# A change to a kernel

A Trainium2 kernel in raw Bass. Each change is traced through the code before it is run; then its result is given, and at the end why.

## The inputs

The reference program's inputs, by name, type and shape:

~~~text
L0_attn_x: float32 [2, 512, 256]
L0_attn_Wqkv: float32 [768, 256]
L0_attn_bqkv: float32 [768]
L0_attn_Wout: float32 [256, 256]
L0_attn_bout: float32 [256]
L0_ffn_router_w: float32 [8, 256]
L0_ffn_w_gate_up: float32 [8, 256, 1024]
L0_ffn_w_down: float32 [8, 512, 256]
L0_ffn_shared_gate_up: float32 [256, 1024]
L0_ffn_shared_down: float32 [512, 256]
~~~

## The kernel

This version passes the check below. Parts that the changes do not touch are left out, as marked.

~~~python
from contextlib import ExitStack
import concourse.bass as bass
from concourse import mybir
ALU = mybir.AluOpType
ACT = mybir.ActivationFunctionType
AX = mybir.AxisListType
F32 = mybir.dt.float32
F32R = mybir.dt.float32r
BF16 = mybir.dt.bfloat16
U32 = mybir.dt.uint32
PE_ENGINE = mybir.EngineType.PE
P = 128
# ... lines 13 to 31 stand in the diff
    NT = NB * S // P
    TB = S // P
    KC = D // P
    E, _, F2 = w_gate_up.shape
    F = F2 // 2
    FC = F // P
    SLOTS = NT + E - 1
    NG = 4
# ... lines 40 to 42 left out
    with ctx:
        def sem(name):
            return ctx.enter_context(nc.semaphore(name))
        BASE = 16512
        KB = 1024
        def at(name, shape, dt, offset):
            return nc.alloc_sbuf_tensor_at(name, shape, dt, offset=BASE + offset)
        x_sb = at("x_sb", [P, NT, D], F32, 0)
# ... lines 51 to 57 stand in the diff
        sgu_raw = at("sgu_raw", [P, KC, F2], F32, 32 * KB)
        sgu_lo = at("sgu_lo", [P, KC, F2], F32R, 32 * KB)
        sdn_raw = at("sdn_raw", [P, FC, D], F32, 40 * KB)
        sdn_lo = at("sdn_lo", [P, FC, D], F32R, 40 * KB)
# ... lines 62 to 68 left out
        v_sb = at("v_sb", [P, NT, H, 32], F32, 96 * KB)
        pT = at("pT", [P, 5, 1024], F32, 112 * KB)
        oT_sb = at("oT_sb", [P, 2, S], F32, 132 * KB)
        ysh_sb = at("ysh_sb", [P, NT, D], F32, 96 * KB)
# ... lines 73 to 99 left out
        ident = little("ident", [P, P], F32, 4)
# ... lines 101 to 118 left out
        lt_b = little("lt_b", [P, P], BF16, 2)
        ones_b = little("ones_b", [P, P], BF16, 2)
        logits = little("logits", [P, NT, E], F32, 4)
        top = little("top", [P, NT], F32, 4)
        hit = little("hit", [P, NT, E], F32, 4)
        onehot = little("onehot", [P, NT, E], F32, 4)
        onehot_b = little("onehot_b", [P, NT, E], BF16, 2)
        first = little("first", [P, NT], F32, 4)
        gate = little("gate", [P, NT], F32, 4)
# ... lines 128 to 137 left out
        pos_u = little("pos_u", [P, NT], U32, 4)
# ... lines 139 to 142 left out
        ps = ctx.enter_context(nc.psum_tensor("ps", [P, 8, 512], F32))
        st_ps = [ps[:, 2 * i:2 * i + 2, :] for i in range(2)]
        m_ps = [ps[:, 4 + i, :] for i in range(2)]
        o_ps = ps[:, 6, :]
        t_ps = ps[:, 7, :]
        xs_dram = nc.dram_tensor("xs_dram", (SLOTS * P, D), F32).ap()
        y_dram = nc.dram_tensor("y_dram", (SLOTS * P, D), F32).ap()
# ... lines 150 to 152 left out
        bo_loaded = sem("bo_loaded")
        wgu_loaded = sem("wgu_loaded")
# ... lines 155 to 158 left out
        dve_step = sem("dve_step")
# ... lines 160 to 162 left out
        var_ready = sem("var_ready")
        rstd_ready = sem("rstd_ready")
        norm_ready = sem("norm_ready")
# ... lines 166 to 169 left out
        m_reduced = sem("m_reduced")
        mT_filled = sem("mT_filled")
        mT_act = sem("mT_act")
        mT_dve = sem("mT_dve")
        max_placed = sem("max_placed")
        st_filled = sem("st_filled")
        exp_done = sem("exp_done")
        causal_done = sem("causal_done")
        pv_done = sem("pv_done")
        oT_copied = sem("oT_copied")
        o_filled = sem("o_filled")
        o_normed = sem("o_normed")
        sh_hi = sem("sh_hi")
        sh_lo = sem("sh_lo")
        post_filled = sem("post_filled")
        post_act = sem("post_act")
        post_dve = sem("post_dve")
        hT_hi_ready = sem("hT_hi_ready")
        hT_lo_ready = sem("hT_lo_ready")
        onehot_ready = sem("onehot_ready")
        top_ready = sem("top_ready")
        gate_ready = sem("gate_ready")
# ... lines 192 to 197 left out
        y_gathered = [sem(f"y_gathered{t}") for t in range(NT)]
# ... lines 199 to 201 left out
        for b in range(NB):
            prep_units += [(f"X{b}{kc}", "AD") for kc in range(KC)]
            prep_units += [(f"QK{b}{mt}", "AD") for mt in range(4)]
            prep_units += [(f"V{b}{i}", "D") for i in range(2)]
# ... lines 206 to 223 stand in the diff
                post_units += [(f"g{s + 1}", "A")]
            post_units += [(f"ht{s}", "D")]
            if s + 2 < SLOTS:
                post_units += [(f"xt{s + 2}", "A")]
# ... lines 228 to 235 stand in the diff
                    ([0, 2], 1), ([1, 3], 1), ([0, 2, 1, 3], 0)]
        def st_plan(u):
# ... lines 238 to 242 left out
        def pt_place(j, kt):
            for u in range(5):
                for j2, kt2, i, c in st_plan(u):
                    if (j2, kt2) == (j, kt):
                        return u, 512 * i + c
# ... lines 248 to 252 left out
        def _(sp):
# ... lines 254 to 256 left out
            sp.wait_ge(zero_ready, 1)
            sp.dma_start(xs_dram.rearrange("(s p) d -> p s d", p=P),
                         zero_sb[:, :].unsqueeze(1).to_broadcast([P, SLOTS, D])).then_inc(slots_zeroed, 16)
            sp.wait_ge(prep_filled, len(prep_units))
            sp.wait_ge(prep_dve, prep.emptied("SK17", "D"))
# ... lines 262 to 275 stand in the diff
                sp.wait_ge(mT_dve, g + 1)
                for par in range(2):
                    for row, src in ((48, mT_hi), (49, mT_lo)):
                        r = 64 * par + row
                        dst = q_op[b][r:r + 1, 2 * gi:2 * gi + 2, :].bitcast(F32)
# ... lines 281 to 297 stand in the diff
                    sp.wait_ge(post_filled, post.filled(f"xt{s - 3}"))
                sp.dma_start(xin[:, s % 3, :], xs_dram[s * P:s * P + P, :]).then_inc(xin_loaded[s % 3], 16)
            for s in range(3):
                load_slots(s)
            for s in range(SLOTS):
                if s + 3 < SLOTS:
                    load_slots(s + 3)
                sp.wait_ge(post_act, post.emptied(f"dn{s}", "A"))
                sp.dma_start(y_dram[s * P:s * P + P, :], ysl[:, s % 2, :]).then_inc(y_stored[s % 2], 16)
            for t in range(NT):
                b, i = divmod(t, TB)
                sp.wait_ge(final_ready, t + 1)
                sp.dma_start(out[b, i * P:i * P + P, :], x_sb[:, t, :]).then_inc(out_stored, 16)
            sp.wait_ge(out_stored, 16 * NT)
        @block.gpsimd
        def _(pool):
            steps = 0
            def step(ins):
                nonlocal steps
                steps += 1
                ins.then_inc(pool_step, 1)
# ... lines 319 to 321 left out
            pool.wait_ge(pool_step, steps)
            step(pool.affine_select(out=ident[:, :], in_=ident[:, :], compare_op=ALU.not_equal, fill=1.0,
# ... lines 324 to 333 stand in the diff
            step(pool.memset(k_rows[:, :], 1.0))
            step(pool.memset(v_sb[:, :, :, 16:32], 1.0))
# ... lines 336 to 349 left out
            for r in (48, 49):
                pool.wait_ge(pool_step, steps)
                step(pool.affine_select(out=k_ones[:, :], in_=k_ones[:, :], compare_op=ALU.not_equal, fill=1.0,
# ... lines 353 to 359 stand in the diff
                    view = pT[:, u, :].rearrange("p (i c) -> p i c", i=2)[:, :, 0:P]
                    pattern = [[0, 2], [1, P]]
                elif u < 4:
                    view = pT[:, u, :].rearrange("p (i c) -> p i c", i=2)[:, :, 0:2 * P]
# ... lines 364 to 369 left out
            def shared_lo(n):
                for c in n:
# ... lines 372 to 377 left out
                    pool.tensor_tensor(o, r, h.bitcast(F32), ALU.subtract).then_inc(sh_lo, 1)
            for g in range(GROUPS):
                for u in range(5):
# ... lines 381 to 388 stand in the diff
            step(pool.memset(ones_b[:, :], 1.0))
            step(pool.memset(ones_e[:, :], 1.0))
            step(pool.iota(desc[:, :], [[-1, E]], base=E, channel_multiplier=0, allow_small_or_imprecise_dtypes=True))
            step(pool.iota(thr[:, :], [[P, E]], base=0, channel_multiplier=0, allow_small_or_imprecise_dtypes=True))
            step(pool.iota(slot_no[:, :], [[1, 16]], base=0, channel_multiplier=0, allow_small_or_imprecise_dtypes=True))
# ... lines 394 to 416 stand in the diff
            act.dma_start(wout_raw[:, :, :], Wout.rearrange("(r p) d -> p r d", p=P)).then_inc(w_loaded, 16)
# ... lines 418 to 420 left out
            def prep_unit(name, out_ap, in_ap, **kw):
                act.wait_ge(prep_filled, prep.filled(name))
# ... lines 423 to 427 left out
            act.wait_ge(prep_filled, prep.filled("RW"))
            act.activation(bqk[:, :], ps[:, prep.bank("RW"), KC * E:KC * E + 4], ACT.Copy).then_inc(bias_loaded, 1)
            prep_unit("RW", rwT_hi[:, :, :].rearrange("p k n -> p (k n)"), ps[:, prep.bank("RW"), 0:KC * E])
            act.wait_ge(bias_loaded, 17)
            for b in range(NB):
# ... lines 433 to 437 left out
                for p in range(8):
                    if p % 2 == 0:
                        prep_unit(f"SQ{b}{p}", q_op[b][:, p, :], ps[:, prep.bank(f"SQ{b}{p}"), :])
                    prep_unit(f"SK{b}{p}", k_op[b][0][:, p, :], ps[:, prep.bank(f"SK{b}{p}"), :],
                              bias=k_ones[:, 0:1], scale=k_rows[:, 0:1])
            def exps(g, u):
# ... lines 444 to 454 stand in the diff
            def max_hi(g):
                act.wait_ge(mT_filled, g + 1)
                if g >= 1:
                    act.wait_ge(max_placed, 64 * g)
                act.activation(mT_hi[:, :], t_ps[0:16, 0:P], ACT.Copy, scale=-1.0).then_inc(mT_act, 1)
            def shared_hi(cs):
                for c in cs:
                    act.wait_ge(shared_loaded, 32)
                    if c < 4:
                        k, half = divmod(c, 2)
                        o, r = (w[:, k, 512 * half:512 * half + 512] for w in (sgu_hi, sgu_raw))
# ... lines 466 to 493 stand in the diff
                act.wait_ge(post_dve, post.emptied(f"U{b}{ft}", "D"))
# ... lines 495 to 518 stand in the diff
                post_unit(f"xt{s}", xinT[:, s % 2, :, :].rearrange("p k t -> p (k t)"),
                          ps[:, post.bank(f"xt{s}"), 0:KC * P])
            def slot_silu(s):
                if s >= 2:
                    act.wait_ge(post_dve, post.emptied(f"u{s - 2}", "D"))
                else:
                    act.wait_ge(post_dve, post.emptied(f"U1{FC - 2 + s}", "D"))
# ... lines 526 to 538 left out
        def _(dve):
            steps = 0
            def step(ins):
                nonlocal steps
                steps += 1
                return ins.then_inc(dve_step, 1)
            def settle():
                dve.wait_ge(dve_step, steps)
            norms = 0
# ... lines 548 to 613 left out
            def maxima(g, banks):
                for i in banks:
                    heads, qt = m_plan()[i]
                    n = M_BANKS * g + i
                    w = P * (qt + 1)
                    dve.wait_ge(m_filled, n + 1)
                    if g >= 2:
                        dve.wait_ge(mT_filled, g - 1)
                    c = 4 * MT_ORDER[heads[0]] + qt
                    dve.tensor_reduce(rmax[:, g % 2, c:c + 4 * (len(heads) - 1) + 1:4],
                                      m_ps[n % 2][:, 0:w * len(heads)].rearrange("p (h c) -> p h c", c=w),
                                      AX.X, ALU.max).then_inc(m_reduced, 1)
            def max_lo(g):
                dve.wait_ge(mT_act, g + 1)
                dve.scalar_tensor_tensor(out=mT_lo[:, :], in0=t_ps[0:16, 0:P], scalar=-1.0,
                                         in1=mT_hi[:, :].bitcast(F32), op0=ALU.mult, op1=ALU.subtract) \
                    .then_inc(mT_dve, 1)
            def normalise(g):
                b, gi = divmod(g, NG)
                dve.wait_ge(o_filled, g + 1)
                blocks = t_ps.rearrange("p (q j c) -> p q j c", q=TB, j=4)
                settle()
                step(dve.reciprocal(orec[:, :].rearrange("p (q j) -> p q j", j=4), blocks[:, :, :, HD]))
                settle()
                dst = tok_sb[:, TB * b:TB * b + TB, 64 * gi:64 * gi + 64].rearrange("p q (j d) -> p q j d", d=HD)
# ... lines 639 to 660 stand in the diff
                    dve.wait_ge(post_filled, post.filled(name))
                    dve.tensor_tensor(tok_sb[:, t:t + 2, :], ps[:, post.bank(name), :].rearrange("p (t d) -> p t d", t=2),
# ... lines 663 to 670 stand in the diff
                for t in batch_tiles(b):
# ... lines 672 to 680 stand in the diff
                dve.wait_ge(post_act, post.emptied(f"G{b}{ft}", "A"))
                if ft >= 2 or b:
                    dve.wait_ge(hT_hi_ready, FC * b + ft - 1)
                    dve.wait_ge(hT_lo_ready, FC * b + ft - 1)
                dve.tensor_tensor(h_sb[:, ft % 2, :], ps[:, post.bank(name), :], silu_sb[:, ft % 2, :], ALU.mult) \
                    .then_inc(post_dve, 1)
            def shared_hidden_lo(b, ft):
                dve.wait_ge(hT_hi_ready, FC * b + ft + 1)
                dve.tensor_tensor(hT_lo[:, ft, :], h_sb[:, ft % 2, :], hT_hi[:, ft, :].bitcast(F32), ALU.subtract) \
                    .then_inc(hT_lo_ready, 1)
            def routing():
                e_bc = [P, NT, E]
                dve.wait_ge(post_dve, post.emptied("R1", "D"))
                dve.wait_ge(rconsts_ready, 1)
                dve.tensor_reduce(top[:, :], logits[:, :, :], AX.X, ALU.max).then_inc(top_ready, 1)
                dve.wait_ge(top_ready, 1)
                step(dve.tensor_tensor(hit[:, :, :], logits[:, :, :], top[:, :].unsqueeze(2).to_broadcast(e_bc), ALU.is_equal))
                settle()
                step(dve.tensor_tensor(hit[:, :, :], hit[:, :, :], desc[:, :].unsqueeze(1).to_broadcast(e_bc), ALU.mult))
                settle()
                step(dve.tensor_reduce(first[:, :], hit[:, :, :], AX.X, ALU.max))
                settle()
                step(dve.tensor_tensor(onehot[:, :, :], hit[:, :, :], first[:, :].unsqueeze(2).to_broadcast(e_bc), ALU.is_equal))
                settle()
                dve.tensor_copy(onehot_b[:, :, :], onehot[:, :, :]).then_inc(onehot_ready, 1)
            def slots():
                dve.wait_ge(post_filled, post.filled("RK"))
                bank = ps[:, post.bank("RK"), :]
                ranks = bank[:, 0:NT * E].rearrange("p (t e) -> p t e", e=E)
# ... lines 710 to 721 left out
                dve.wait_ge(post_dve, post.emptied("RK", "D"))
# ... lines 723 to 726 left out
                dve.tensor_copy(pos_u[:, :], pos_f[:, :]).then_inc(pos_ready, 1)
# ... lines 728 to 731 left out
                settle()
                dve.tensor_scalar(own_u[:, :], own_f[:, :], float(E - 1), None, ALU.min).then_inc(owner_ready, 1)
                dve.wait_ge(gate_ready, 1)
# ... lines 735 to 758 stand in the diff
                dve.wait_ge(post_act, post.emptied(f"g{s}", "A"))
                if s >= 2:
                    dve.wait_ge(post_filled, post.filled(f"ht{s - 2}"))
                else:
                    dve.wait_ge(hT_lo_ready, NB * FC)
                dve.tensor_tensor(h_sb[:, s % 2, :], ps[:, post.bank(name), :], silu_sb[:, s % 2, :], ALU.mult) \
                    .then_inc(post_dve, 1)
            slot_mul(0)
            for s in range(SLOTS):
                name = f"ht{s}"
                dve.wait_ge(post_filled, post.filled(name))
                if s >= 2:
                    dve.wait_ge(post_filled, post.filled(f"dn{s - 2}"))
                dve.tensor_copy(rhT[:, s % 2, :, :].rearrange("p k t -> p (k t)"), ps[:, post.bank(name), :]) \
# ... lines 773 to 787 stand in the diff
                for t in (2 * i, 2 * i + 1):
                    dve.tensor_tensor(x_sb[:, t, :], x_sb[:, t, :], ysh_sb[:, t, :], ALU.add).then_inc(final_ready, 1)
        @block.tensor
        def _(pe):
            def mm(o, lhsT, rhs, start, stop):
                return pe.matmul(o, lhsT, rhs, start=start, stop=stop)
# ... lines 794 to 825 left out
            def hl(hi, lo, *index):
                return hi[index], lo[index]
            every = slice(None)
            for b in range(NB):
                toks = slice(S * b, S * b + S)
# ... lines 831 to 856 left out
            def m_scores(g, banks):
                b, gi = divmod(g, NG)
                for i in banks:
                    heads, qt = m_plan()[i]
                    n = M_BANKS * g + i
                    if n >= 2:
                        pe.wait_ge(m_reduced, n - 1)
                    w = P * (qt + 1)
                    for k, j in enumerate(heads):
                        pair = 2 * gi + j // 2
                        mm(m_ps[n % 2][:, w * k:w * k + w], q_op[b][:, pair, qt * P:qt * P + P],
                           k_op[b][j % 2][:, pair, 0:w], k == 0, False)
                    for k in range(len(heads)):
                        last = mm(m_ps[n % 2][:, w * k + w - P:w * k + w], ident_b[:, :], mask2[:, 0, :],
                                  False, k == len(heads) - 1)
# ... lines 872 to 879 stand in the diff
                n = 5 * g + u
                if u == 0:
                    pe.wait_ge(max_placed, 64 * (g + 1))
                if n >= 2:
                    pe.wait_ge(exp_done, n - 1)
                opened = set()
                plan = st_plan(u)
                for k, (j, kt, i, c) in enumerate(plan):
                    pair = 2 * gi + j // 2
                    w = S - kt * P
                    closes = all(i2 != i for _, _, i2, _ in plan[k + 1:])
                    last = mm(st_ps[n % 2][:, i, c:c + w], k_op[b][j % 2][:, pair, kt * P:kt * P + P],
# ... lines 892 to 913 stand in the diff
                    last = pe.transpose(t_ps[:, P * qt:P * qt + P], oT_sb[:, g % 2, P * qt:P * qt + P], ident[:, :])
# ... lines 915 to 949 stand in the diff
                    for engine, s in (("A", post_act), ("D", post_dve)):
# ... lines 951 to 1005 stand in the diff
                    for n in range(2):
                        c = P * (2 * i + n)
                        last = split_mm(bank[:, D * n:D * n + D],
# ... lines 1009 to 1014 stand in the diff
            def owner(s):
                return nc.values_load(own_u[0:1, s:s + 1], engines=(PE_ENGINE,), min_val=0, max_val=E - 1,
                                      skip_runtime_bounds_check_because="own_u is clamped to 0..E-1 when it is written")
            def slot_xT(s):
# ... lines 1019 to 1022 left out
                last.then_inc(post_filled, 1)
            def slot_half(s, e, half):
                name = f"{'gu'[half]}{s}"
                bank = enter_post(name)
                pe.wait_ge(post_act, post.emptied(f"xt{s}", "A"))
# ... lines 1028 to 1077 left out
~~~

## The check

Each version is built for the chip and then run in the instruction-level simulator with its race detector on. The run must end, and the outputs must be finite and agree with the reference within bounds. A version can fail by a data race, a semaphore race, a deadlock, NaN or inf, wrong values, a read of memory that it has not written, or a refusal by the build. The simulator fills memory that was never written with NaN and refuses most reads of bytes that still belong to an earlier tile.

## Change 1, to the kernel above

~~~diff
--- before.py
+++ after.py
@@ -13,19 +13,21 @@
 NEG = -1e30
 EPS = 1e-5
 class Banks:
-    def __init__(self, units):
+    def __init__(self, units, n_first=0, first=()):
         self.names = [n for n, _ in units]
         self.index = {n: i for i, n in enumerate(self.names)}
         self.who = dict(units)
+        self.banks = [first[i % len(first)] if i < n_first else (i - n_first) % 8 for i in range(len(units))]
     def bank(self, name):
-        return self.index[name] % 8
+        return self.banks[self.index[name]]
     def filled(self, name):
         return self.index[name] + 1
     def emptied(self, name, engine):
         return sum(engine in self.who[n] for n in self.names[: self.index[name] + 1])
     def before(self, name):
-        i = self.index[name] - 8
-        return self.names[i] if i >= 0 else None
+        i = self.index[name]
+        same = [j for j in range(i) if self.banks[j] == self.banks[i]]
+        return self.names[same[-1]] if same else None
 def build_block(nc, x, Wqkv, bqkv, Wout, bout, router_w, w_gate_up, w_down, shared_gate_up, shared_down, out):
     NB, S, D = x.shape
     H, HD = 16, 16
@@ -51,7 +53,8 @@
         tok_sb = at("tok_sb", [P, NT, D], F32, 8 * KB)
         tT_hi = at("tT_hi", [P, KC, NT * P], F32R, 16 * KB)
         tT_lo = at("tT_lo", [P, KC, NT * P], F32R, 24 * KB)
-        yg_sb = at("yg_sb", [P, NT, D], F32, 16 * KB)
+        rowT_hi = [at(f"rowT_hi{b}", [P, KC, S], F32R, (188, 16)[b] * KB) for b in range(NB)]
+        rowT_lo = [at(f"rowT_lo{b}", [P, KC, S], F32R, (192, 24)[b] * KB) for b in range(NB)]
         q_op = [at(f"q_op{b}", [P, 8, S], F32R, (32 + 32 * b) * KB) for b in range(NB)]
         k_op = [[at(f"k_even{b}", [P, 8, S], F32R, (48 + 32 * b) * KB),
                  at(f"k_odd{b}", [P, 8, S], F32R, (188, 16)[b] * KB)] for b in range(NB)]
@@ -206,18 +209,19 @@
             for p in range(8):
                 prep_units += [(f"SQ{b}{p}", "D" if p % 2 else "A"), (f"SK{b}{p}", "AD")]
         prep = Banks(prep_units)
-        post_units = []
-        for b in range(NB):
-            post_units += [(f"A{b}{kc}", "AD") for kc in range(KC)]
-            post_units += [(f"OP{b}{i}", "D") for i in range(2)]
-        for b in range(NB):
-            post_units += [(f"X{b}{kc}", "AD") for kc in range(KC)]
-            post_units += [(f"R{b}", "D")]
-            if b == 1:
-                post_units += [("RK", "D")]
-            for ft in range(FC):
-                post_units += [(f"G{b}{ft}", "A"), (f"U{b}{ft}", "D")]
-            post_units += [(f"DN{b}{i}", "A") for i in range(2)]
+        def attn_out_units(b):
+            return [(f"A{b}{kc}", "AD") for kc in range(KC)] + [(f"OP{b}{i}", "D") for i in range(2)]
+        def router_units(b):
+            return [(f"X{b}{kc}", "AD") for kc in range(KC)] + [(f"R{b}", "D")]
+        def hidden_units(b, fts):
+            return [(f"{n}{b}{ft}", who) for ft in fts for n, who in (("G", "A"), ("U", "D"))]
+        def down_units(b):
+            return [(f"DN{b}{i}", "A") for i in range(2)]
+        post_units = attn_out_units(0) + router_units(0)
+        n_early = len(post_units)
+        post_units += hidden_units(0, [0]) + attn_out_units(1)[:2] + hidden_units(0, [1]) + attn_out_units(1)[2:]
+        post_units += hidden_units(0, [2, 3]) + down_units(0) + router_units(1)
+        post_units += hidden_units(1, [0]) + [("RK", "D")] + hidden_units(1, [1, 2, 3]) + down_units(1)
         post_units += [("xt0", "A"), ("g0", "A"), ("u0", "D"), ("xt1", "A")]
         for s in range(SLOTS):
             if s + 1 < SLOTS:
@@ -228,8 +232,9 @@
             if s + 1 < SLOTS:
                 post_units += [(f"u{s + 1}", "D")]
             post_units += [(f"dn{s}", "A")]
-        post = Banks(post_units)
+        post = Banks(post_units, n_early, (4, 5))
         GROUPS = NB * NG
+        LAG = 3
         M_BANKS = 11
         def m_plan():
             return [([0], 3), ([1], 3), ([2], 3), ([3], 3), ([0], 2), ([1], 2), ([2], 2), ([3], 2),
@@ -262,14 +267,9 @@
             sp.wait_ge(prep_act, prep.emptied("SK17", "A"))
             sp.wait_ge(slots_zeroed, 16)
             wgu_v = wgu_sb[:, :].rearrange("p (e k n) -> p e k n", e=E, k=KC)
-            next_expert = 0
-            def load_wgu(n):
-                nonlocal next_expert
-                for _ in range(n):
-                    if next_expert < E:
-                        sp.dma_start(wgu_v[:, next_expert, :, :],
-                                     w_gate_up[next_expert].rearrange("(k p) n -> p k n", p=P)).then_inc(wgu_loaded, 16)
-                        next_expert += 1
+            def load_wgu(experts):
+                for e in experts:
+                    sp.dma_start(wgu_v[:, e, :, :], w_gate_up[e].rearrange("(k p) n -> p k n", p=P)).then_inc(wgu_loaded, 16)
             for g in range(GROUPS):
                 b, gi = divmod(g, NG)
                 sp.wait_ge(mT_act, g + 1)
@@ -281,17 +281,19 @@
                         sp.dma_start(dst.rearrange("o j (t k) -> o (j t) k", k=P),
                                      src[8 * par:8 * par + 8, :].bitcast(F32)).then_inc(max_placed, 16)
                 if g < 3:
-                    load_wgu(2)
+                    load_wgu((2 * g, 2 * g + 1))
                 if g == 5:
                     sp.wait_ge(st_filled, 5 * NG)
                     sp.dma_start(sgu_raw[:, :, :], shared_gate_up.rearrange("(k p) n -> p k n", p=P)).then_inc(shared_loaded, 16)
                     sp.dma_start(sdn_raw[:, :, :], shared_down.rearrange("(k p) n -> p k n", p=P)).then_inc(shared_loaded, 16)
-                    load_wgu(2)
+                    load_wgu((E - 1,))
                     sp.dma_start(bo_bc[:, :], row_broadcast(bout, 0, D)).then_inc(bo_loaded, 16)
             sp.wait_ge(st_filled, 5 * GROUPS)
             wdn_v = wdn_sb[:, :].rearrange("p (e k n) -> p e k n", e=E, k=FC)
             for e in range(E):
                 sp.dma_start(wdn_v[:, e, :, :], w_down[e].rearrange("(k p) n -> p k n", p=P)).then_inc(wdn_loaded, 16)
+            sp.wait_ge(post_filled, post.filled("U03"))
+            load_wgu((E - 2,))
             sp.wait_ge(scattered, 16 * NT)
             def load_slots(s):
                 if s >= 3:
@@ -324,10 +326,13 @@
                                     base=0, pattern=[[-1, P]], channel_multiplier=1))
             pool.wait_ge(pool_step, steps)
             pool.memset(k_ones[:, :], 0.0).then_inc(consts_ready, 1)
-            def rstd_of(n, tiles):
-                pool.wait_ge(var_ready, n + 1)
+            norms = 0
+            def rstd_of(tiles):
+                nonlocal norms
+                norms += 1
+                pool.wait_ge(var_ready, norms)
                 pool.tensor_tensor(rstd[:, tiles], var_e[:, tiles], mhalf[:, tiles], ALU.pow).then_inc(rstd_ready, 1)
-            rstd_of(0, slice(0, TB))
+            rstd_of(slice(0, TB))
             step(pool.memset(sel[:, :, :, :].bitcast(F32), 0.0))
             step(pool.memset(mask2[:, :, :], 0.0))
             step(pool.memset(ident_b[:, :], 0.0))
@@ -353,7 +358,7 @@
                                         base=-r, pattern=[[-64, 2]], channel_multiplier=1))
             pool.wait_ge(pool_step, steps)
             pool.memset(rmax[:, :, :], 0.0).then_inc(consts_ready, 1)
-            rstd_of(1, slice(TB, 2 * TB))
+            rstd_of(slice(TB, 2 * TB))
             def causal(g, u):
                 pool.wait_ge(exp_done, 5 * g + u + 1)
                 if u < 2:
@@ -381,8 +386,10 @@
                     causal(g, u)
                 if g == 5:
                     shared_lo([0, 1])
+                    rstd_of(slice(0, TB))
                 if g == 6:
                     shared_lo([2, 3])
+                    rstd_of(slice(0, TB))
             shared_lo([4, 5])
             pool.wait_ge(o_filled, GROUPS)
             step(pool.memset(lt_b[:, :], 1.0))
@@ -394,23 +401,22 @@
             pool.wait_ge(pool_step, steps)
             pool.affine_select(out=lt_b[:, :], in_=lt_b[:, :], compare_op=ALU.is_gt, fill=0.0, base=0,
                                pattern=[[1, P]], channel_multiplier=-1).then_inc(rconsts_ready, 1)
-            for n in range(2, 2 + 2 * NB):
-                b = (n - 2) % NB
-                rstd_of(n, slice(TB * b, TB * b + TB))
+            rstd_of(slice(TB, 2 * TB))
+            rstd_of(slice(TB, 2 * TB))
             pool.wait_ge(slots_zeroed, 16)
             pool.wait_ge(pos_ready, 1)
             for t in range(NT):
                 pool.wait_ge(gated_ready, t + 1)
                 pool.indirect_dma_start(xs_dram, bass.IndirectOffsetOnAxis(pos_u[:, t:t + 1], 0),
                                         tok_sb[:, t, :], None).then_inc(scattered, 16)
+            pool.wait_ge(post_act, post.emptied("DN11", "A"))
             pool.wait_ge(y_stored[0], 16 * ((SLOTS + 1) // 2))
             pool.wait_ge(y_stored[1], 16 * (SLOTS // 2))
             for t in range(NT):
-                pool.indirect_dma_start(yg_sb[:, t, :], None, y_dram,
-                                        bass.IndirectOffsetOnAxis(pos_u[:, t:t + 1], 0)).then_inc(y_gathered[t], 16)
-            for n in range(2 + 2 * NB, 2 + 2 * NB + NT // 2):
-                t = 2 * (n - 2 - 2 * NB)
-                rstd_of(n, slice(t, t + 2))
+                pool.indirect_dma_start(ysh_sb[:, t, :], None, y_dram, bass.IndirectOffsetOnAxis(pos_u[:, t:t + 1], 0),
+                                        compute_op=ALU.add).then_inc(y_gathered[t], 16)
+            for t in range(0, NT, 2):
+                rstd_of(slice(t, t + 2))
         @block.scalar
         def _(act):
             act.dma_start(wqkv_raw[:, :, :], Wqkv.rearrange("(r p) d -> p r d", p=P)).then_inc(w_loaded, 16)
@@ -444,11 +450,11 @@
                 n = 5 * g + u
                 act.wait_ge(st_filled, n + 1)
                 if g >= 1:
-                    act.wait_ge(pv_done, 3 * (g - 1) + (1, 1, 2, 2, 3)[u])
+                    act.wait_ge(pv_done, 4 * (g - 1) + (1, 1, 3, 3, 4)[u])
                 act.activation(pT[:, u, :], st_ps[n % 2].rearrange("p i c -> p (i c)"), ACT.Exp, scale=SCALE) \
                     .then_inc(exp_done, 1)
             def oT_copy(g):
-                act.wait_ge(pv_done, 3 * g + 3)
+                act.wait_ge(pv_done, 4 * g + 4)
                 if g >= 2:
                     act.wait_ge(o_filled, g - 1)
                 act.activation(oT_sb[:, g % 2, :], o_ps, ACT.Copy).then_inc(oT_copied, 1)
@@ -466,28 +472,31 @@
                     else:
                         o, r = (w[:, 2 * (c - 4):2 * (c - 4) + 2, :] for w in (sdn_hi, sdn_raw))
                     act.activation(o, r, ACT.Copy).then_inc(sh_hi, 1)
-            for s in range(GROUPS + 3):
-                if 0 <= s - 2 < GROUPS:
-                    exps(s - 2, 0)
-                if 0 <= s - 3 < GROUPS:
-                    oT_copy(s - 3)
-                if 0 <= s - 1 < GROUPS:
-                    max_hi(s - 1)
-                if 0 <= s - 2 < GROUPS:
-                    for u in range(1, 5):
-                        exps(s - 2, u)
-                if s == 7:
-                    shared_hi([0, 1])
-                if s == 8:
-                    shared_hi([2, 3])
-                if s == 9:
-                    shared_hi([4, 5])
             def post_unit(name, out_ap, in_ap, func=ACT.Copy):
                 act.wait_ge(post_filled, post.filled(name))
                 return act.activation(out_ap, in_ap, func).then_inc(post_act, 1)
-            for b in range(NB):
+            def transposed_hi(b, name):
                 for kc in range(KC):
-                    post_unit(f"A{b}{kc}", tT_hi[:, kc, S * b:S * b + S], ps[:, post.bank(f"A{b}{kc}"), :])
+                    post_unit(f"{name}{b}{kc}", rowT_hi[b][:, kc, :], ps[:, post.bank(f"{name}{b}{kc}"), :])
+            for s in range(GROUPS + LAG + 1):
+                e = s - LAG
+                if 0 <= e < GROUPS:
+                    exps(e, 0)
+                if 0 <= e - 1 < GROUPS:
+                    oT_copy(e - 1)
+                if 0 <= s - 1 < GROUPS:
+                    max_hi(s - 1)
+                if 0 <= e < GROUPS:
+                    for u in range(1, 5):
+                        exps(e, u)
+                if s == GROUPS:
+                    transposed_hi(0, "A")
+                    shared_hi([0, 1])
+                if s == GROUPS + 1:
+                    shared_hi([2, 3])
+                if s == GROUPS + 2:
+                    shared_hi([4, 5])
+                    transposed_hi(0, "X")
             def shared_hidden(b, ft):
                 post_unit(f"G{b}{ft}", silu_sb[:, ft % 2, :], ps[:, post.bank(f"G{b}{ft}"), :], ACT.Silu)
             def shared_hidden_hi(b, ft):
@@ -495,24 +504,30 @@
                 if b == 1:
                     act.wait_ge(post_filled, post.filled("DN01"))
                 act.activation(hT_hi[:, ft, :], h_sb[:, ft % 2, :], ACT.Copy).then_inc(hT_hi_ready, 1)
-            for b in range(NB):
-                for kc in range(KC):
-                    post_unit(f"X{b}{kc}", tT_hi[:, kc, S * b:S * b + S], ps[:, post.bank(f"X{b}{kc}"), :])
-                if b == 1:
-                    act.wait_ge(top_ready, 1)
-                    act.activation(gate[:, :], top[:, :], ACT.Sigmoid).then_inc(gate_ready, 1)
-                for ft in range(FC):
+            def shared_units(b, fts):
+                for ft in fts:
                     if b or ft >= 2:
                         bb, ff = (b, ft - 2) if ft >= 2 else (b - 1, ft + 2)
                         act.wait_ge(post_dve, post.emptied(f"U{bb}{ff}", "D"))
                     shared_hidden(b, ft)
                     if ft >= 1:
                         shared_hidden_hi(b, ft - 1)
-                shared_hidden_hi(b, FC - 1)
+                    if ft == FC - 1:
+                        shared_hidden_hi(b, ft)
+            def shared_down(b):
                 for i in range(2):
                     name = f"DN{b}{i}"
                     post_unit(name, ysh_sb[:, TB * b + 2 * i:TB * b + 2 * i + 2, :].rearrange("p t d -> p (t d)"),
                               ps[:, post.bank(name), :])
+            shared_units(0, [0])
+            transposed_hi(1, "A")
+            shared_units(0, [1, 2, 3])
+            shared_down(0)
+            transposed_hi(1, "X")
+            act.wait_ge(top_ready, 1)
+            act.activation(gate[:, :], top[:, :], ACT.Sigmoid).then_inc(gate_ready, 1)
+            shared_units(1, [0, 1, 2, 3])
+            shared_down(1)
             def slot_xT(s):
                 if s >= 2:
                     act.wait_ge(post_filled, post.filled(f"u{s - 2}"))
@@ -639,22 +654,14 @@
                 dve.tensor_tensor(dst, blocks[:, :, :, 0:HD],
                                   orec[:, :].rearrange("p (q j) -> p q j", j=4).unsqueeze(3).to_broadcast([P, TB, 4, HD]),
                                   ALU.mult).then_inc(o_normed, 1)
-            for s in range(GROUPS + 3):
-                if 0 <= s - 1 < GROUPS:
-                    max_lo(s - 1)
-                if s < GROUPS:
-                    maxima(s, range(0, 9))
-                if 0 <= s - 3 < GROUPS:
-                    normalise(s - 3)
-                if s < GROUPS:
-                    maxima(s, range(9, M_BANKS))
-            dve.wait_ge(bo_loaded, 16)
-            for b in range(NB):
+            def transposed_lo(b, name):
                 for kc in range(KC):
-                    name = f"A{b}{kc}"
-                    dve.wait_ge(post_act, post.emptied(name, "A"))
-                    dve.tensor_tensor(tT_lo[:, kc, S * b:S * b + S], ps[:, post.bank(name), :],
-                                      tT_hi[:, kc, S * b:S * b + S].bitcast(F32), ALU.subtract).then_inc(post_dve, 1)
+                    unit = f"{name}{b}{kc}"
+                    dve.wait_ge(post_act, post.emptied(unit, "A"))
+                    dve.tensor_tensor(rowT_lo[b][:, kc, :], ps[:, post.bank(unit), :],
+                                      rowT_hi[b][:, kc, :].bitcast(F32), ALU.subtract).then_inc(post_dve, 1)
+            def projected(b):
+                dve.wait_ge(bo_loaded, 16)
                 for i in range(2):
                     name = f"OP{b}{i}"
                     t = TB * b + 2 * i
@@ -663,8 +670,8 @@
                                       bo_bc[:, :].unsqueeze(1).to_broadcast([P, 2, D]), ALU.add).then_inc(post_dve, 1)
                 dve.wait_ge(post_dve, post.emptied(f"OP{b}1", "D"))
                 norm_stats(tok_sb, batch_tiles(b))
-            for b in range(NB):
-                dve.wait_ge(rstd_ready, NB + b + 1)
+            def residual(b):
+                dve.wait_ge(rstd_ready, norms)
                 for t in batch_tiles(b):
                     step(norm_apply(tok_sb, tok_sb, t))
                 settle()
@@ -672,9 +679,34 @@
                     step(dve.tensor_tensor(x_sb[:, t, :], x_sb[:, t, :], tok_sb[:, t, :], ALU.add))
                 settle()
                 norm_stats(x_sb, batch_tiles(b))
-                dve.wait_ge(rstd_ready, 2 * NB + b + 1)
+            def second_norm(b):
+                dve.wait_ge(rstd_ready, norms)
                 for t in batch_tiles(b):
                     norm_apply(tok_sb, x_sb, t).then_inc(norm_ready, 1)
+            def take_logits(b):
+                name = f"R{b}"
+                dve.wait_ge(post_filled, post.filled(name))
+                dve.tensor_copy(logits[:, TB * b:TB * b + TB, :].rearrange("p t e -> p (t e)"),
+                                ps[:, post.bank(name), 0:TB * E]).then_inc(post_dve, 1)
+            for s in range(GROUPS + LAG + 1):
+                if s < GROUPS:
+                    maxima(s, range(0, 3))
+                if 0 <= s - 1 < GROUPS:
+                    max_lo(s - 1)
+                if s < GROUPS:
+                    maxima(s, range(3, 9))
+                if 0 <= s - LAG - 1 < GROUPS:
+                    normalise(s - LAG - 1)
+                if s < GROUPS:
+                    maxima(s, range(9, M_BANKS))
+                if s == GROUPS:
+                    transposed_lo(0, "A")
+                    projected(0)
+                if s == GROUPS + 1:
+                    residual(0)
+                if s == GROUPS + 2:
+                    second_norm(0)
+                    transposed_lo(0, "X")
             def shared_hidden(b, ft):
                 name = f"U{b}{ft}"
                 dve.wait_ge(post_filled, post.filled(name))
@@ -735,24 +767,28 @@
                 for t in range(NT):
                     dve.tensor_scalar(tok_sb[:, t, :], tok_sb[:, t, :], gate[:, t:t + 1], None, ALU.mult) \
                         .then_inc(gated_ready, 1)
-            for b in range(NB):
-                for kc in range(KC):
-                    name = f"X{b}{kc}"
-                    dve.wait_ge(post_act, post.emptied(name, "A"))
-                    dve.tensor_tensor(tT_lo[:, kc, S * b:S * b + S], ps[:, post.bank(name), :],
-                                      tT_hi[:, kc, S * b:S * b + S].bitcast(F32), ALU.subtract).then_inc(post_dve, 1)
-                name = f"R{b}"
-                dve.wait_ge(post_filled, post.filled(name))
-                dve.tensor_copy(logits[:, TB * b:TB * b + TB, :].rearrange("p t e -> p (t e)"),
-                                ps[:, post.bank(name), 0:TB * E]).then_inc(post_dve, 1)
-                if b == 1:
-                    routing()
-                    slots()
-                for ft in range(FC):
+            def shared_units(b, fts):
+                for ft in fts:
                     shared_hidden(b, ft)
                     if ft >= 1:
                         shared_hidden_lo(b, ft - 1)
-                shared_hidden_lo(b, FC - 1)
+                    if ft == FC - 1:
+                        shared_hidden_lo(b, ft)
+            take_logits(0)
+            shared_units(0, [0])
+            transposed_lo(1, "A")
+            shared_units(0, [1])
+            projected(1)
+            shared_units(0, [2])
+            residual(1)
+            shared_units(0, [3])
+            second_norm(1)
+            transposed_lo(1, "X")
+            take_logits(1)
+            routing()
+            shared_units(1, [0])
+            slots()
+            shared_units(1, [1, 2, 3])
             def slot_mul(s):
                 name = f"u{s}"
                 dve.wait_ge(post_filled, post.filled(name))
@@ -773,15 +809,12 @@
                     .then_inc(post_dve, 1)
                 if s + 1 < SLOTS:
                     slot_mul(s + 1)
-            dve.wait_ge(post_act, post.emptied("DN11", "A"))
             for i in range(NT // 2):
                 for t in (2 * i, 2 * i + 1):
                     dve.wait_ge(y_gathered[t], 16)
-                    step(dve.tensor_tensor(ysh_sb[:, t, :], ysh_sb[:, t, :], yg_sb[:, t, :], ALU.add))
-                settle()
                 norm_stats(ysh_sb, [2 * i, 2 * i + 1])
             for i in range(NT // 2):
-                dve.wait_ge(rstd_ready, 3 * NB + i + 1)
+                dve.wait_ge(rstd_ready, norms - NT // 2 + i + 1)
                 for t in (2 * i, 2 * i + 1):
                     step(norm_apply(ysh_sb, ysh_sb, t))
                 settle()
@@ -872,8 +905,8 @@
                     last.then_inc(m_filled, 1)
             def max_transpose(g):
                 pe.wait_ge(m_reduced, M_BANKS * (g + 1))
-                if g >= 3:
-                    pe.wait_ge(o_normed, g - 2)
+                if g >= LAG + 1:
+                    pe.wait_ge(o_normed, g - LAG)
                 pe.transpose(t_ps[0:16, 0:P], rmax[:, g % 2, :], ident[:, :]).then_inc(mT_filled, 1)
             def st_scores(g, u):
                 b, gi = divmod(g, NG)
@@ -892,22 +925,20 @@
                               q_op[b][:, pair, kt * P:S], i not in opened, closes)
                     opened.add(i)
                 last.then_inc(st_filled, 1)
-            def pv(g, kts, units):
+            def pv(g, kt, units):
                 b, gi = divmod(g, NG)
                 pe.wait_ge(causal_done, 5 * g + units)
-                if kts[0] == 0 and g >= 1:
+                if kt == 0 and g >= 1:
                     pe.wait_ge(oT_copied, g)
-                for kt in kts:
-                    for j in range(4):
-                        u, c = pt_place(j, kt)
-                        w = S - kt * P
-                        last = pe.matmul(o_ps[32 * j:32 * j + 32, kt * P:S], v_sb[:, TB * b + kt, 4 * gi + j, :],
-                                         pT[:, u, c:c + w], start=kt == 0, stop=kt == 2,
-                                         tile_position=(0, 32 * j))
+                for j in range(4):
+                    u, c = pt_place(j, kt)
+                    w = S - kt * P
+                    last = pe.matmul(o_ps[32 * j:32 * j + 32, kt * P:S], v_sb[:, TB * b + kt, 4 * gi + j, :],
+                                     pT[:, u, c:c + w], start=kt == 0, stop=kt == 2, tile_position=(0, 32 * j))
                 last.then_inc(pv_done, 1)
             def o_transposes(g):
                 pe.wait_ge(oT_copied, g + 1)
-                pe.wait_ge(mT_dve, min(g + 3, GROUPS))
+                pe.wait_ge(mT_dve, min(g + LAG + 1, GROUPS))
                 if g >= 1:
                     pe.wait_ge(o_normed, g)
                 for qt in range(TB):
@@ -915,35 +946,6 @@
                 last.then_inc(o_filled, 1)
             pe.wait_ge(prep_dve, prep.emptied("SK17", "D"))
             pe.wait_ge(prep_act, prep.emptied("SK17", "A"))
-            for s in range(GROUPS + 3):
-                e, m = s - 2, s
-                on_e, on_m = 0 <= e < GROUPS, m < GROUPS
-                if on_e:
-                    st_scores(e, 0)
-                if 0 <= s - 3 < GROUPS:
-                    pv(s - 3, (2,), 5)
-                if 0 <= s - 1 < GROUPS:
-                    max_transpose(s - 1)
-                if on_m:
-                    m_scores(m, range(0, 3))
-                if on_e:
-                    st_scores(e, 1)
-                if on_m:
-                    m_scores(m, range(3, 6))
-                if on_e:
-                    pv(e, (0,), 2)
-                    st_scores(e, 2)
-                if on_m:
-                    m_scores(m, range(6, 9))
-                if 0 <= s - 3 < GROUPS:
-                    o_transposes(s - 3)
-                if on_e:
-                    st_scores(e, 3)
-                if on_m:
-                    m_scores(m, range(9, M_BANKS))
-                if on_e:
-                    st_scores(e, 4)
-                    pv(e, (1, 3), 4)
             def enter_post(name):
                 prev = post.before(name)
                 if prev:
@@ -951,55 +953,93 @@
                         if engine in post.who[prev]:
                             pe.wait_ge(s, post.emptied(prev, engine))
                 return ps[:, post.bank(name), :]
-            pe.wait_ge(o_normed, GROUPS)
-            pe.wait_ge(exp_done, 5 * GROUPS)
-            for b in range(NB):
+            def transposed(b, name):
                 for kc in range(KC):
-                    bank = enter_post(f"A{b}{kc}")
+                    bank = enter_post(f"{name}{b}{kc}")
                     for i in range(TB):
                         last = pe.transpose(bank[:, P * i:P * i + P], tok_sb[:, TB * b + i, kc * P:kc * P + P], ident[:, :])
                     last.then_inc(post_filled, 1)
+            def out_projection(b):
                 for i in range(2):
                     bank = enter_post(f"OP{b}{i}")
                     pe.wait_ge(post_dve, post.emptied(f"A{b}1", "D"))
                     for n in range(2):
-                        t = TB * b + 2 * i + n
+                        c = P * (2 * i + n)
                         last = split_mm(bank[:, D * n:D * n + D],
-                                        [(hl(tT_hi, tT_lo, every, kc, slice(t * P, t * P + P)),
+                                        [(hl(rowT_hi[b], rowT_lo[b], every, kc, slice(c, c + P)),
                                           hl(woT_hi, woT_lo, every, kc, every)) for kc in range(KC)])
                     last.then_inc(post_filled, 1)
-            for b in range(NB):
-                toks = slice(S * b, S * b + S)
-                pe.wait_ge(norm_ready, TB * NB + TB * (b + 1))
-                for kc in range(KC):
-                    bank = enter_post(f"X{b}{kc}")
-                    for i in range(TB):
-                        last = pe.transpose(bank[:, P * i:P * i + P], tok_sb[:, TB * b + i, kc * P:kc * P + P], ident[:, :])
-                    last.then_inc(post_filled, 1)
+            def router(b):
                 bank = enter_post(f"R{b}")
                 pe.wait_ge(post_dve, post.emptied(f"X{b}1", "D"))
                 for i in range(TB):
-                    t = TB * b + i
                     last = split_mm(bank[:, E * i:E * i + E],
-                                    [(hl(tT_hi, tT_lo, every, kc, slice(t * P, t * P + P)),
+                                    [(hl(rowT_hi[b], rowT_lo[b], every, kc, slice(i * P, i * P + P)),
                                       hl(rwT_hi, rwT_lo, every, kc, every)) for kc in range(KC)])
                 last.then_inc(post_filled, 1)
-                if b == 1:
-                    bank = enter_post("RK")
-                    pe.wait_ge(onehot_ready, 1)
-                    oh = onehot_b[:, :, :].rearrange("p t e -> p (t e)")
-                    mm(bank[:, 0:NT * E], lt_b[:, :], oh, True, False)
-                    for k in range(1, NT):
-                        mm(bank[:, E * k:NT * E], ones_b[:, :], oh[:, 0:(NT - k) * E], False, False)
-                    for k in range(NT):
-                        last = mm(bank[:, NT * E:NT * E + E], ones_b[:, :], oh[:, E * k:E * k + E], False, k == NT - 1)
-                    last.then_inc(post_filled, 1)
-                pe.wait_ge(sh_lo, 6)
-                for ft in range(FC):
+            for s in range(GROUPS + LAG + 1):
+                e, m = s - LAG, s
+                on_e, on_m = 0 <= e < GROUPS, m < GROUPS
+                if on_e:
+                    st_scores(e, 0)
+                if on_m:
+                    m_scores(m, (0, 1))
+                if 0 <= e - 1 < GROUPS:
+                    pv(e - 1, 2, 5)
+                if 0 <= s - 1 < GROUPS:
+                    max_transpose(s - 1)
+                if on_m:
+                    m_scores(m, (2,))
+                if on_e:
+                    st_scores(e, 1)
+                if on_m:
+                    m_scores(m, (3, 4))
+                if on_e:
+                    st_scores(e, 2)
+                    pv(e, 0, 2)
+                if on_m:
+                    m_scores(m, (5, 6))
+                if on_e:
+                    st_scores(e, 3)
+                if on_m:
+                    m_scores(m, (7,))
+                if 0 <= e - 1 < GROUPS:
+                    o_transposes(e - 1)
+                if on_m:
+                    m_scores(m, (8,))
+                if on_e:
+                    st_scores(e, 4)
+                if on_m:
+                    m_scores(m, (9, 10))
+                if on_e:
+                    pv(e, 1, 4)
+                    pv(e, 3, 4)
+                if s == GROUPS:
+                    pe.wait_ge(m_reduced, M_BANKS * GROUPS)
+                    transposed(0, "A")
+                    out_projection(0)
+                if s == GROUPS + 2:
+                    pe.wait_ge(norm_ready, TB * NB + TB)
+                    transposed(0, "X")
+                    router(0)
+            def ranks():
+                bank = enter_post("RK")
+                pe.wait_ge(onehot_ready, 1)
+                oh = onehot_b[:, :, :].rearrange("p t e -> p (t e)")
+                mm(bank[:, 0:NT * E], lt_b[:, :], oh, True, False)
+                for k in range(1, NT):
+                    mm(bank[:, E * k:NT * E], ones_b[:, :], oh[:, 0:(NT - k) * E], False, False)
+                for k in range(NT):
+                    last = mm(bank[:, NT * E:NT * E + E], ones_b[:, :], oh[:, E * k:E * k + E], False, k == NT - 1)
+                last.then_inc(post_filled, 1)
+            def hidden(b, fts):
+                for ft in fts:
                     for name, c in ((f"G{b}{ft}", ft * P), (f"U{b}{ft}", F + ft * P)):
                         bank = enter_post(name)
                         split_mm(bank, [(hl(sgu_hi, sgu_lo, every, kc, slice(c, c + P)),
-                                         hl(tT_hi, tT_lo, every, kc, toks)) for kc in range(KC)]).then_inc(post_filled, 1)
+                                         hl(rowT_hi[b], rowT_lo[b], every, kc, every))
+                                        for kc in range(KC)]).then_inc(post_filled, 1)
+            def down(b):
                 for i in range(2):
                     bank = enter_post(f"DN{b}{i}")
                     pe.wait_ge(hT_lo_ready, FC * (b + 1))
@@ -1009,6 +1049,22 @@
                                         [(hl(hT_hi, hT_lo, every, ft, slice(c, c + P)),
                                           hl(sdn_hi, sdn_lo, every, ft, every)) for ft in range(FC)])
                     last.then_inc(post_filled, 1)
+            pe.wait_ge(exp_done, 5 * GROUPS)
+            pe.wait_ge(sh_lo, 6)
+            hidden(0, [0])
+            pe.wait_ge(o_normed, GROUPS)
+            transposed(1, "A")
+            hidden(0, [1])
+            out_projection(1)
+            hidden(0, [2, 3])
+            down(0)
+            pe.wait_ge(norm_ready, 2 * TB * NB)
+            transposed(1, "X")
+            router(1)
+            hidden(1, [0])
+            ranks()
+            hidden(1, [1, 2, 3])
+            down(1)
             pe.wait_ge(owner_ready, 1)
             pe.wait_ge(wgu_loaded, 16 * E)
             pe.wait_ge(wdn_loaded, 16 * E)
~~~

### Trace

1. Diff, in order:
- `Banks`: per-unit bank list, `before` by same bank.
- `yg_sb` goes; `rowT_hi/lo` appear at 188/192 KB (b=0) and 16/24 KB (b=1).
- `post_units` reordered; first 7 units on banks 4, 5; `LAG = 3`.
- SP: `load_wgu(experts)`; expert E-2 loads after `U03`.
- Pool: `rstd_of` counts; two calls move into g==5, 6; the gather accumulates into `ysh_sb`.
- ACT: `pv_done` becomes 4 per group; batch 0 tail enters the loop.
- DVE: same interleaving; maxima split 0-2, 3-8, 9-10; the `ysh+yg` add goes.
- PE: `pv` per kt, new loop, new tail order.

2. Bank list. Early units A00, A01, OP00, OP01, X00, X01, R0 get 4,5,4,5,4,5,4. Then G00=0, U00=1, A10=2, A11=3, G01=4, U01=5, OP10=6, OP11=7, G02=0, U02=1, G03=2, U03=3, DN00=4, DN01=5, X10=6, X11=7, R1=0, G10=1, U10=2, RK=3. Does an attention bank get overwritten while still being read? Banks 4, 5 are `m_ps`: `pe.wait_ge(m_reduced, M_BANKS * GROUPS)` is 88, all maxima. G01 and U01 reach R0 and X01 through `before`. Banks 0-3 are `st_ps`, covered by `exp_done` 40. Bank 6 is `o_ps`: `o_transposes(7)` waited `oT_copied` 8. Bank 7 is `t_ps`: `o_normed` 8 precedes OP11. Closed.

3. Unit order against cumulative counts. ACT issues A00, A01, X00, X01, G00, A10, A11, G01, G02, G03, DN00, DN01, X10, X11, G10..G13, DN10, DN11; the "A" entries of the list read the same. DVE issues A00, A01, OP00, OP01, X00, X01, R0, U00, A10, A11, U01, OP10, OP11, U02, U03, X10, X11, R1, U10, RK, U11..U13; the list agrees. PE fills in the list's order. So no `filled` or `emptied` value names another unit.

4. Who owns `rowT` bytes? Sizes: 2·512·4 = 4 KiB each, so b=0 takes 188-196 KB inside `k_odd0` (16 KiB, 188-204), and b=1 lies inside `k_odd1` (16-32). ACT writes rowT0 after `post_filled` of A00. PE issues that transpose at s=8, after `st_scores(3)` (s=6), the last `k_odd0` reader. The Trainium skill's TensorE page has matmuls complete in program order. rowT1 is written after A10, behind all `st_scores`. Closed.

5. Could expert loads hit rowT0? The `wgu_sb` base is left out; each expert is 2·1024·4 = 8 KiB if F2 is 1024. The only load held back is E-2, which matches 188-196 KB. It waits on `post.filled("U03")`; U03 is rowT0's last reader, A00/X0 writes precede through `post_act`/`post_dve`. Expert E-1 waits `st_filled` 20, all batch 0 scores. Counts: 0-5, 7, 6 make `wgu_loaded` 128 = 16·E.

6. `pv` counts. Order kt 0, 1, 3, 2 gives 1, 2, 3, 4. Old thresholds (1,1,2,2,3) mapped onto groups (0), (1,3), (2) become (1,1,3,3,4). `oT_copy` waits 4g+4. `start=kt == 0` is first and `stop=kt == 2` last. Correct.

7. Loop trips. At s=0 only `m_scores(0)` runs. At s=4: PE `st_scores(1,0)` needs `max_placed` 128, supplied after `max_lo(1)` at s=2. `max_transpose(3)` has no o_normed wait (g=3 < 4); its `t_ps` predecessor is `max_lo(2)`, issued in DVE iteration 3 before maxima 3-10 that give `m_reduced` 44. `o_transposes(0)` waits `mT_dve` 4 = `max_lo(3)` of the same trip. DVE reaches it after maxima 0-2; bank 2 comes after `max_transpose(3)` on PE, which needs only `m_reduced` 44. No circle. At s=5 `max_transpose(4)` waits `o_normed` 1, `normalise(0)` of trip 4. At s=11 only `pv(7,2)` and `o_transposes(7)` remain.

8. Is `tok_sb` batch 0 complete when A00 is transposed? `normalise(3)` runs in DVE trip 7. `m_reduced` 88 alone would lean on queue order, but `o_transposes(4)` at s=8 waits `o_normed` 4, as does `max_transpose(7)` (7-3). That semaphore closes it.

9. Circle at s=8..10? Pool: causal(5), `shared_lo([0,1])`, rstd. ACT reaches `shared_hi([0,1])` after `transposed_hi(0,"A")`, which needs PE past `pv(5,3)`, needing causal 29: already issued by Pool. DVE `projected(0)` gives var 3 and needs `bo_loaded`, issued by SP at g==5. At s=9 residual(0) takes rstd 3 and gives var 4, which Pool takes after causal(6). causal(7) follows; PE's `pv(7,0)` waits for it. `second_norm(0)` raises `norm_ready` from 8 to 12 = TB·NB+TB. ACT s=9 needs only exps(6), `oT_copy(5)` and `shared_hi`. It drains.

10. Tail. DVE U02 needs hT_hi 1 and hT_lo 1; `shared_units(0,[1])` supplies hT_lo 1, ACT supplies hT_hi 1 after G01. `second_norm(1)` brings `norm_ready` to 16 = 2·TB·NB. Pool's two batch-1 rstd calls match vars 5 and 6. PE's DN0 precedes X1: it needs hT_lo 4, from DVE `shared_units(0,[3])` before `second_norm(1)`. `routing` needs no ACT; `slots` gets RK after U10. It ends.

11. `norms` on DVE: the increment is in left-out lines. If it counts `norm_stats` calls, as Pool's does, there are 2+4+4 = 10 and final waits are 7..10, equal to the old 3·NB+i+1.

12. The accumulating gather. The Trainium skill's DMA page puts accumulation on SWDGE only, and this one is issued from `pool`. It also warns that other accesses of the same bytes must be finished: ACT's writes to `ysh_sb` are covered by `post.emptied("DN11", "A")`, y_dram by both `y_stored` waits, DVE by `y_gathered[t]`. Each t is a distinct tile with one gather. `ysh_sb` lies over `v_sb`; DN00 is filled behind every `pv`.

13. Names: `def shared_down` in the scalar body shadows the argument only there; SP still reads the tensor.

14. No fault remains in printed lines. The riskiest access is rowT0 inside `k_odd0` and beside the expert loads, closed by `sp.wait_ge(post_filled, post.filled("U03"))`. Remaining doubt lies in left-out placements and the builder's view of the accumulating gather. The forecast is a pass.

Verdict before the run: it passes the check (chance of passing: 82 in 100).

### Result

The version passed the check.

## Why change 1 passed

A near version failed with a data race:

~~~text
PsumBankConflict: PSUM bank conflict (core 0): DVE READ(ps) and the earlier PE WRITE(ps) both use PSUM bank 7, partitions 0-31, and nothing orders them: the earlier instruction is PE instruction #812 and engine DVE is only synchronized with PE instructions through #811.
Prior Instruction I-2947 :  PE Matmult wait:S[sh_lo]>=6 out=[dt.float32@ps_set+3584:[[4096, 128], [1, 512]]] in=[dt.float32r@rowT_hi0_53_set:[[1024, 128], [1, 512]], dt.float32r@sgu_hi_67_set:[[2048, 128], [1, 128]]] start_tensor_calc=True stop_tensor_calc=False tile_size=(128, 128) tile_position=(0, 0) 
[cut]
~~~

From that version to this one:

~~~diff
--- before.py
+++ after.py
@@ -18,5 +18,5 @@
         self.index = {n: i for i, n in enumerate(self.names)}
         self.who = dict(units)
-        self.banks = [first[i % len(first)] if i < n_first else i % 8 for i in range(len(units))]
+        self.banks = [first[i % len(first)] if i < n_first else (i - n_first) % 8 for i in range(len(units))]
     def bank(self, name):
         return self.banks[self.index[name]]
~~~

The change puts `hidden(0, [0])` ahead of `pe.wait_ge(o_normed, GROUPS)`. In the kernel before the change that wait stood before every post unit. The units moved ahead of it must therefore stay off bank 7, `t_ps`, which `normalise` reads on VectorE.

`(i - n_first) % 8` ensures that for G00. It has index 7 and `n_first` is 7, so it takes bank 0 and U00 takes bank 1. Both are `st_ps` banks, closed by `pe.wait_ge(exp_done, 5 * GROUPS)`. The first late unit on bank 7 is OP11, behind the `o_normed` wait.

The near version used `i % 8`, so G00 took bank 7. Its message prints exactly that write: `rowT_hi0` with `sgu_hi`, `wait:S[sh_lo]>=6`, output at `ps_set+3584`, and 3584 is 7 × 512. The DVE read is not printed in full; it is likely `normalise(7)`, ordered by `o_filled` only up to the last transpose, likely #811, while the write is #812.

The rule comes from the message: accesses by two engines to one PSUM bank and the same partitions need an order. The Trainium skill's PSUM page says the same of one bank and 32-partition quadrant, and that the chip raises an error instead of arbitrating. Neither version is shown run on a chip.

The trace in hindsight. Step 2 decided it: it lists "G00=0, U00=1" and closes bank 7 with "`o_normed` 8 precedes OP11". The recount agrees: late units start at index 7, so OP11 (index 14) is the first of them on bank 7. Step 14 calls rowT0 the riskiest access; the near run shows that the bank of G00 was the place that broke.

Two points leaned on left-out lines: step 5's placement of expert E-2 at 188-196 KB, and step 11's count of `norms`. The pass is evidence for both in the simulator but prints neither. It also settles that the build and simulator accept the accumulating gather of step 12; its behaviour on a chip is not run.

To carry over. When work is moved ahead of a wait that guarded a whole PSUM pool, work out the bank of each moved unit from its index and match it with that bank's last reader and the wait that still covers it. A changed start offset in a round-robin bank rule can decide the case.
